# A change to a kernel

A Trainium2 kernel in raw Bass. Each change is traced through the code before it is run; then its result is given, and at the end why.

## The inputs

The reference program's inputs, by name, type and shape:

~~~text
x: float32 [64, 32, 256]
ctx_1024: float32 [64, 257, 128]
mask_BxS2_bf1: bool [64, 257]
L0_xattn_Wq: float32 [256, 2048]
L0_xattn_Wk: float32 [128, 1024]
L0_xattn_Wv: float32 [128, 1024]
L0_xattn_Wo: float32 [2048, 256]
L0_attn_Wqkv_w: float32 [768, 256]
L0_attn_Wqkv_b: float32 [768]
L0_attn_out_w: float32 [256, 256]
L0_attn_out_b: float32 [256]
L0_ffn_router_w: float32 [64, 256]
L0_ffn_w_gate: float32 [64, 256, 96]
L0_ffn_w_up: float32 [64, 256, 96]
L0_ffn_w_down: float32 [64, 96, 256]
L1_xattn_Wq: float32 [256, 2048]
L1_xattn_Wk: float32 [128, 2048]
L1_xattn_Wv: float32 [128, 2048]
L1_xattn_Wo: float32 [2048, 256]
L1_xattn_gq: float32 [128]
L1_xattn_gk: float32 [128]
L1_attn_wq_codes: float32 [256, 2048]
L1_attn_wq_scales: float32 [8, 2048]
L1_attn_bq: float32 [2048]
L1_attn_wk_codes: float32 [256, 2048]
L1_attn_wk_scales: float32 [8, 2048]
L1_attn_bk: float32 [2048]
L1_attn_wv_codes: float32 [256, 2048]
L1_attn_wv_scales: float32 [8, 2048]
L1_attn_bv: float32 [2048]
L1_attn_wo_codes: float32 [2048, 256]
L1_attn_wo_scales: float32 [64, 256]
L1_attn_bo: float32 [256]
L1_ffn_gate_w: float32 [256, 8]
L1_ffn_fc1_w: float32 [8, 256, 256]
L1_ffn_fc1_b: float32 [8, 256]
L1_ffn_fc2_w: float32 [8, 256, 256]
L1_ffn_fc2_b: float32 [8, 256]
L1_ffn_alpha: float32 [8]
~~~

## The kernel

This version passes the check below. Parts that the changes do not touch are left out, as marked.

~~~python
from contextlib import ExitStack
import concourse.bass as bass
from concourse import mybir
ALU = mybir.AluOpType
ACT = mybir.ActivationFunctionType
F32 = mybir.dt.float32
U32 = mybir.dt.uint32
AX_X = mybir.AxisListType.X
P = 128
B, T, D = 64, 32, 256
S2, DC = 257, 128
H, HD = 16, 128
KVH = 8
AH, AD = 16, 16
# ... lines 15 to 17 left out
NC = D // P
NT = B * T // P
BT = P // T
# ... lines 21 to 24 left out
FOLDED = NC * P + D
# ... lines 26 to 28 left out
PAIR = S2 + (S2 - 1) // P * DC
NOWHERE = SLOTS
class Chain:
    def __init__(self, eng, sem, base=0, passed=None):
        self.eng, self.sem, self.base, self.passed, self.n = eng, sem, base, passed, 0
    def __call__(self, ins, alone=False):
# ... lines 35 to 39 left out
def apart(eng, passed):
    eng.sem_inc(passed, 1)
class Scope:
    def __init__(self, nc, ctx, name):
        self.nc, self.ctx, self.name, self.sems = nc, ctx, name, []
    def sb(self, name, shape, dt=F32):
        return self.ctx.enter_context(self.nc.sbuf_tensor(f"{self.name}_{name}", shape, dt))
    def ps(self, name, shape=(P, 512), dt=F32):
        return self.ctx.enter_context(self.nc.psum_tensor(f"{self.name}_{name}_ps", list(shape), dt))
    def sem(self, name):
        handle = self.ctx.enter_context(self.nc.semaphore(f"{self.name}_{name}"))
        self.sems.append(handle)
        return handle
# ... lines 53 to 62 left out
def begin(nc, I, x_sb, ident, folded):
    with ExitStack() as ctx:
        sc = Scope(nc, ctx, "in")
        QUARTERS = 4
        HQ, KVQ = H // QUARTERS, KVH // QUARTERS
# ... lines 68 to 71 left out
        x_loaded, padded, zeroed, made = sc.sem("x_loaded"), sc.sem("padded"), sc.sem("zeroed"), sc.sem("made")
# ... lines 73 to 76 left out
        def _(sp):
            for q in range(QUARTERS):
                cols, kv_cols, heads = (slice(q * n, (q + 1) * n) for n in (HQ * HD, KVQ * HD, HQ))
# ... lines 80 to 86 left out
        def _(pe):
            def turn(h):
                if h % HQ == 0:
                    pe.wait_ge(loaded[h // HQ], 64)
                if h > 1:
                    pe.wait_ge(wT_ready, h - 1)
                ps, kv = turned_ps[h % 2], slice(h // 2 * HD, (h // 2 + 1) * HD)
                for c in range(NC):
                    pe.transpose(ps[:, c * P:(c + 1) * P], wq[:, c, h * HD:(h + 1) * HD], ident[:, :])
                pe.transpose(ps[:, 2 * P:3 * P], wk[:, kv], ident[:, :])
                pe.transpose(ps[:, 3 * P:4 * P], wv[:, kv], ident[:, :]).then_inc(turned, 1)
            def product(h):
# ... lines 99 to 101 left out
                w, ps = wT[:, h % 2], prod_ps[h % 2]
# ... lines 103 to 112 left out
        def _(dve):
            dve.memset(x_sb[:, NT:, :], 0.0).then_inc(padded, 1)
            dve.wait_ge(padded, 1)
            for h in range(H):
# ... lines 117 to 119 left out
                w, ps = wT[:, h % 2], turned_ps[h % 2]
# ... lines 121 to 136 left out
class KeyNorms:
    NQ = H * HD // 512
    HQ = H // NQ
    PAIR = 2
    def __init__(self, sc, ident, ctxT, wk, stats, sums, rk_dram, chunks, banks=NQ, spans=(), groups=()):
        self.ident, self.ctxT, self.wk, self.stats, self.sums, self.rk_dram = ident, ctxT, wk, stats, sums, rk_dram
# ... lines 143 to 169 left out
    def turn(self, pe, j):
        a, b = self.groups[j]
        pe.wait_ge(self.inverted, j + 1)
        if j:
            pe.wait_ge(self.rk_kept, j)
        for c in range(a, b):
            n = self.rows(c)
            ins = pe.transpose(self.rk_ps[0:H, (c - a) * P:(c - a) * P + n], self.sums[0:n, c, :], self.ident[0:n, 0:n])
        ins.then_inc(self.rk_turned, 1)
# ... lines 179 to 202 left out
    def stat(self, dve, c, q):
        n, m = self.rows(c), self.order[c] * self.NQ + q
        dve.wait_ge(self.keyed, m + 1)
        for p in range(self.HQ // self.PAIR):
            heads = slice(p * self.PAIR * HD, (p + 1) * self.PAIR * HD)
# ... lines 208 to 251 left out
def cross_attention(nc, I, layer, x_sb, ident, ctxT, folded, spare, rk_dram, last_cols, pairs, slots_all=None,
                    weights_all=None, slot_out=None, after=None):
    with ExitStack() as ctx:
        sc = Scope(nc, ctx, f"xa{layer}")
        G = 2
        NB = G * BT
        R = H * T // P
        HR = H // R
        ST = NB * R
        ITERS = NT // G
        N = G * P
        HP = H // 2
        RING, SCALES = (8, 4) if layer else (4, 2)
        ROWS = 8
        CTX_AHEAD = 4
        EARLY, EXP_AHEAD = 2, 4
        SR, AHEAD, ROWS_AT_ONCE = (10, 6, 2) if layer else (8, 4, 1)
        KB = S2 // P
# ... lines 270 to 287 left out
        top = sc.sb("top", [P, SR])
        total, share = sc.sb("total", [P, SR]), sc.sb("share", [P, SR])
        probsT = sc.sb("probsT", [P, 2, KB, H * T])
        mixT = sc.sb("mixT", [P, H, N])
# ... lines 292 to 311 left out
        score_ps = [sc.ps(f"score{n}") for n in range(2)]
        probsT_ps = [sc.ps(f"probsT{n}") for n in range(2)]
        mix_ps = [sc.ps(f"mix{n}") for n in range(2)]
# ... lines 315 to 318 left out
        passed, act_passed, pool_passed = sc.sem("passed"), sc.sem("act_passed"), sc.sem("pool_passed")
# ... lines 320 to 329 left out
        n_made, n_squared, n_summed, rows_ready = sc.sem("n_made"), sc.sem("n_squared"), sc.sem("n_summed"), sc.sem("rows_ready")
        bias_ready = sc.sem("bias_ready")
        scored, exped = sc.sem("scored"), sc.sem("exped")
        weighed, shifted = sc.sem("weighed"), sc.sem("shifted")
        probs_ready, turned, turned_kept = sc.sem("probs_ready"), sc.sem("turned"), sc.sem("turned_kept")
        mixed = sc.sem("mixed")
# ... lines 336 to 398 left out
        def _(pe):
# ... lines 400 to 444 left out
            def turn(i, s):
                pe.wait_ge(probs_ready, i * ST + s + 1)
                pe.wait_ge(turned_kept, i * ST + max(s - 1, 0))
                for k in range(KB):
                    ins = pe.transpose(probsT_ps[s % 2][:, k * P:(k + 1) * P], probs[:, s % SR, k * P:(k + 1) * P], ident[:, :])
                ins.then_inc(turned, 1)
            def mix(i, m):
                b, half, k = m // (2 * KB), m // KB % 2, m % KB
                if k == 0:
                    pe.wait_ge(turned_kept, i * ST + (b * R + (half + 1) * (R // 2)))
                    if half == 0:
                        pe.wait_ge(mix_kept, i * NB + max(b - 1, 0))
                        if layer == 0:
                            pe.wait_ge(keys_ready, i * NB + b + 1)
                cols = slice(half * (H * T // 2), (half + 1) * (H * T // 2))
                ins = pe.matmul(mix_ps[b % 2][:, cols], keys[:, b % RING, k, :], probsT[:, b % 2, k, cols],
                                start=(k == 0), stop=(k == KB - 1))
                if half == 1 and k == KB - 1:
                    ins.then_inc(mixed, 1)
# ... lines 464 to 538 left out
        def _(act):
# ... lines 540 to 553 left out
            def exp(i, s):
# ... lines 555 to 561 left out
                act.activation(probs[:, s % SR, :], probs[:, s % SR, :], ACT.Exp, bias=least,
                               scale=scale, accum_out=total[:, col]).then_inc(exped, 1)
            def keep_turned(i, s):
                b, r = s // R, s % R
                if r == 0:
                    act.wait_ge(mixed, i * NB + max(b - 1, 0) + RING)
# ... lines 568 to 571 left out
            def keep_mix(i, b):
                if b == 0:
                    act.wait_ge(projected, i * G)
                act.wait_ge(mixed, i * NB + b + 1 + RING)
# ... lines 576 to 580 left out
            def iteration(i, last):
# ... lines 582 to 599 left out
                if layer == 1:
                    act.wait_ge(rows_ready, i + 2)
# ... lines 602 to 608 left out
            if layer == 1:
                act.wait_ge(rows_ready, 1)
# ... lines 611 to 618 left out
        def _(dve):
            FIRST = 1 + EXP_AHEAD // ROWS_AT_ONCE
            LINKS = 1 + ST // ROWS_AT_ONCE
# ... lines 622 to 629 left out
            def normalize(g):
                dve.wait_ge(rstd_ready, g + 1)
                dve.wait_ge(x_turned, g)
                for t in range(G):
                    dve.tensor_scalar(xn[:, t, :], x_sb[:, bass.ds(g * G + t, 1), :], mv[:, t, 0:1], rstd[:, t:t + 1],
                                      ALU.subtract, ALU.mult).then_inc(normed, 1)
# ... lines 636 to 641 left out
            def keep_queries(g, more=False):
                for hp in range(1, HP, 2):
                    dve.wait_ge(q_made, g * HP + hp + 1)
                    dve.tensor_copy(qT[:, :, 2 * hp:2 * hp + 2, :].rearrange("p b h t -> p h b t"),
                                    misc_ps[1][:, :].rearrange("p (h b t) -> p h b t", h=2, t=T)).then_inc(q_kept_dve, 1)
# ... lines 647 to 649 left out
            def weigh(i, s):
# ... lines 651 to 656 left out
                else:
                    if s == 0:
                        dve.wait_ge(rows_ready, i + 1)
# ... lines 660 to 663 left out
                dve.wait_ge(scored, i * ST + s + 1)
                apart(dve, passed)
                dve.tensor_tensor_reduce(out=probs[:, s % SR, :], in0=score_ps[s % 2][:, 0:S2], in1=other, scale=1.0,
                                         scalar=start, op0=op, op1=pick, accum_out=top[:, col]).then_inc(weighed, 1)
            def shift_rows(i, first):
                b, r, cols = first // R, first % R, slice(first % SR, first % SR + ROWS_AT_ONCE)
                dve.wait_ge(weighed, i * ST + (first + ROWS_AT_ONCE + PRE))
                apart(dve, passed)
                dve.scalar_tensor_tensor(out=shift[:, cols], in0=top[:, cols], scalar=-1.0,
                                         in1=row_scale[:, b // BT, b % BT, r:r + ROWS_AT_ONCE], op0=ALU.mult, op1=ALU.mult
                                         ).then_inc(shifted, 1)
# ... lines 675 to 679 left out
            def share_out(i, first, link):
                dve.wait_ge(exped, i * ST + (first + ROWS_AT_ONCE))
                cols = slice(first % SR, first % SR + ROWS_AT_ONCE)
# ... lines 683 to 686 left out
            def add(i, t):
                dve.wait_ge(projected, i * G + t + 1)
                tile = x_sb[:, bass.ds(i * G + t, 1), :].rearrange("p a d -> p (a d)")
                dve.tensor_tensor(tile, tile, misc_ps[t][:, 0:D], ALU.add).then_inc(added, 1)
            def take(j, n):
# ... lines 692 to 697 left out
                dve.scalar_tensor_tensor(out=tile, in0=got[:, t, k, :], scalar=weights_all[:, bass.ds(((j + 1) * G + t) * K0 + k, 1)],
                                         in1=tile, op0=ALU.mult, op1=ALU.add).then_inc(taken[t], 1)
# ... lines 700 to 740 left out
            if layer == 0:
                dve.wait_ge(rows_loaded, 16)
                dve.tensor_reduce(any_row[:, :], mask_rows[:, :], AX_X, ALU.max).then_inc(any_ready, 1)
                dve.wait_ge(any_ready, 1)
                dve.tensor_scalar(any_diag[:, :], ident[0:B, 0:B], any_row[:, 0:1], None, ALU.mult).then_inc(any_ready, 1)
            normalize(0)
            if layer == 0:
# ... lines 748 to 750 left out
                dve.tensor_copy(last_cols[:, :], score_ps[0][:, 0:B])
                dve.tensor_copy(every_last, score_ps[0][:, 0:B]).then_inc(last_kept, 1)
# ... lines 753 to 758 left out
                dve.tensor_tensor(last_ctx[:, :], every_last, any_key[:, :], ALU.mult).then_inc(last_ready, 1)
# ... lines 760 to 766 left out
            assert link.n == FIRST, link.n
            with dve.Fori(0, ITERS - 2 if layer else ITERS - 1) as i:
# ... lines 769 to 773 left out
        def _(pool):
            LINKS = 1 + NB if layer == 0 else 1 + 2
            FIRST = 1 if layer == 0 else 1 + 2
            def norm_scale(g, link):
                pool.wait_ge(var_ready, g + 1)
                apart(pool, pool_passed)
                link(pool.tensor_scalar(rstd[:, :], mv[:, :, 1], LN_EPS, None, ALU.add))
                pool.tensor_tensor(rstd[:, :], rstd[:, :], minus_half[:, 0:G], ALU.pow).then_inc(rstd_ready, 1)
            def mask_bias(i, b, link):
                pool.wait_ge(bias_ready, i * NB + b)
                pool.wait_ge(weighed, (i * NB + b) * R)
                apart(pool, pool_passed)
                link(pool.tensor_copy(valid[:, :], mask[:, bass.ds(i * NB + b, 1), :].rearrange("p a s -> p (a s)")),
                     alone=True)
                pool.tensor_scalar(bias[:, b % 2, :], valid[:, :], 1.0, -1e30, ALU.subtract, ALU.mult
                                   ).then_inc(bias_ready, 1)
            def less_last(i, b):
                pool.wait_ge(keys_loaded[b % ROWS], i * (LOADS * NB // ROWS) + LOADS * (b // ROWS + 1))
                pool.wait_ge(mixed, i * NB + (b + 1))
                pool.wait_ge(keys_stored[b % RING], i * (16 * NB // RING) + 16 * (b // RING + 1))
                apart(pool, pool_passed)
                pool.tensor_tensor(keys[:, b % RING], rows[:, b % ROWS], last_key[:, b % ROWS, :].unsqueeze(1).broadcast_to([P, KB, DC]), ALU.subtract
                                   ).then_inc(keys_ready, 1)
            def row_scales(g, link):
                flat = q_rms[:, :, :].rearrange("p g h -> p (g h)")
                pool.wait_ge(n_summed, g * (G * NQ) + G * NQ)
                apart(pool, pool_passed)
                link(pool.tensor_scalar(flat, q_sum[:, :, :].rearrange("p g h -> p (g h)"), 1.0 / HD, LN_EPS,
                                        ALU.mult, ALU.add))
                link(pool.tensor_tensor(flat, flat, minus_half[:, :], ALU.pow), alone=True)
                for b in range(BT):
                    for j in range(HR):
                        ins = pool.tensor_scalar(
                            row_scale[j * T:(j + 1) * T, :, b, :],
                            q_rms[b * T:(b + 1) * T, :, :].rearrange("p g (r j) -> p g r j", j=HR)[:, :, :, j],
                            SCALE, None, ALU.mult)
                ins.then_inc(rows_ready, 1)
                pool.wait_ge(rows_ready, g + 1)
                apart(pool, pool_passed)
            def iteration(i, last, more):
                link = Chain(pool, pool_chain, i * LINKS + FIRST, pool_passed)
                for b in range(NB):
# ... lines 816 to 824 left out
                    if more:
                        if b:
                            pool.wait_ge(mixed, i * NB + (RING + b))
                            apart(pool, pool_passed)
# ... lines 829 to 833 left out
                assert last or link.n == LINKS, link.n
            def next_places(g):
                if not isinstance(g, int) or g > 1:
                    for t in range(G):
                        pool.wait_ge(taken[t], (g - 1) * K0)
                apart(pool, pool_passed)
                pool.tensor_copy(places[:, :, :], slots_all[:, bass.ds(g * G, G), :]).then_inc(placed, 1)
                pool.wait_ge(placed, g)
                apart(pool, pool_passed)
# ... lines 843 to 863 left out
            assert link.n == FIRST, link.n
            with pool.Fori(0, ITERS - 2 if layer else ITERS - 1) as i:
# ... lines 866 to 873 left out
def key_scales(ctxT):
    R = H * T // P
# ... lines 876 to 878 left out
    return dve.bn_aggr(mv[:, :], stats[:, :])
def rstd_of(pool, mv, rstd, minus_half, link):
    link(pool.tensor_scalar(rstd[:, :], mv[:, 1:2], LN_EPS, None, ALU.add))
    return pool.tensor_tensor(rstd[:, :], rstd[:, :], minus_half[:, :], ALU.pow)
def per_head(x, n=T):
    return x.unsqueeze(2).broadcast_to([P, H, n])
def self_attention(nc, I, x_sb, ident, folded, wk_next, router, slot_rows, slot_out):
# ... lines 886 to 926 stand in the diff
            sp.dma_start(out_rows[:, :, :], I["L0_attn_out_w"].rearrange("(c p) d -> p c d", p=P)).then_inc(loaded, 16)
            with nc.allow_non_contiguous_dma(reason="one bias per partition"):
                sp.dma_start(bias_qkv[:, :], I["L0_attn_Wqkv_b"].rearrange("(c p) -> p c", p=P)).then_inc(loaded, 16)
            sp.dma_start(bias_out[:, :], I["L0_attn_out_b"].partition_broadcast(P)).then_inc(loaded, 16)
            sp.dma_start(wk_next[:, :], I["L1_xattn_Wk"]).then_inc(ahead_loaded, 16)
            sp.dma_start(router[:, :], I["L0_ffn_router_w"]).then_inc(ahead_loaded, 16)
            zeros = x_sb[:, NT:, :].rearrange("p a d -> p (a d)")
# ... lines 934 to 940 left out
        def _(pe):
# ... lines 942 to 955 left out
            def project_v(n, odd):
                pe.wait_ge(v_kept, n)
                for c in range(NC):
                    ins = pe.matmul(v_ps[:, 0:D], xnT[:, odd, c, :], wT[:, c, 2 * D:3 * D], start=(c == 0), stop=(c == NC - 1))
                ins.then_inc(v_made, 1)
            def score(n, odd):
                pe.wait_ge(heads_ready, NC * n + NC)
                pe.wait_ge(qk_kept, 2 * NC * (n + 1))
# ... lines 964 to 981 stand in the diff
                for c in range(NC):
                    ins = pe.matmul(out_ps[:, 0:D], mixT[:, c, :], outT[:, c, :], start=(c == 0), stop=(c == NC - 1))
                ins.then_inc(projected, 1)
            pe.wait_ge(loaded, 64)
            for m in range(3 * NC + NC):
                if m > 1:
                    pe.wait_ge(w_kept, m - 1)
                src = w_rows[:, m, :] if m < 3 * NC else out_rows[:, m - 3 * NC, :]
                for c in range(NC):
# ... lines 991 to 997 stand in the diff
            turn_x(1)
            project_qk(1, 1)
            score(0, 0)
            turn_x(2)
# ... lines 1002 to 1017 stand in the diff
                act.wait_ge(x_turned, n + 1)
                act.activation(xnT[:, odd, :, :], turn_ps[:, 0:D].rearrange("p (c t) -> p c t", c=NC), ACT.Copy).then_inc(xnT_ready, 1)
            def keep_qk(n, odd):
                act.wait_ge(qk_made, n + 1)
                for m in range(2 * NC):
# ... lines 1023 to 1054 stand in the diff
            keep_xnT(1, 1)
            keep_qk(1, 1)
# ... lines 1057 to 1079 stand in the diff
                dve.wait_ge(rstd_ready, n + 1)
# ... lines 1081 to 1103 stand in the diff
                stats_of(n, link)
# ... lines 1105 to 1124 stand in the diff
        def _(pool):
            pool.memset(minus_half[:, :], -0.5).then_inc(half_set, 1)
            pool.memset(head_mask[:, :], 1.0).then_inc(mask_step, 1)
            pool.wait_ge(mask_step, 1)
            pool.affine_select(out=head_mask[:, :], in_=head_mask[:, :], compare_op=ALU.is_ge, fill=0.0, base=0,
                               pattern=[[-AD, HC]], channel_multiplier=1).then_inc(mask_step, 1)
            pool.wait_ge(mask_step, 2)
# ... lines 1132 to 1137 stand in the diff
                pool.wait_ge(var_ready, n + 1)
                apart(pool, passed)
                rstd_of(pool, mv, rstd, minus_half, link).then_inc(rstd_ready, 1)
            def add_bias(n):
                pool.wait_ge(normed, n + 1)
                apart(pool, passed)
                pool.tensor_tensor(tile_of(n), tile_of(n), bias_out[:, :], ALU.add).then_inc(based, 1)
# ... lines 1145 to 1155 stand in the diff
            scale_of(2)
            mask_keys(1, 1)
            scale_of(3)
            pool.wait_ge(loaded, 64)
            add_bias(0)
            def turn(n, odd):
                mask_keys(n + 1, 1 - odd)
                scale_of(n + 3)
                add_bias(n)
            turns(pool, turn)
            add_bias(NT - 1)
def route(nc, I, x_sb, ident, router, slots_all, weights_all, slot_rows, norms_of, w_in, w_out, next_loads):
    with ExitStack() as ctx:
        sc = Scope(nc, ctx, "rt")
# ... lines 1170 to 1174 left out
        prob, rest, chosen, before = (sc.sb(n, [P, E0]) for n in ("prob", "rest", "chosen", "before"))
        gate, code, picked = sc.sb("gate", [P, E0]), sc.sb("code", [P, E0]), sc.sb("picked", [P, K0, E0])
        top, best, scale = sc.sb("top", [P, 1]), sc.sb("best", [P, K0]), sc.sb("scale", [P, 4])
# ... lines 1178 to 1181 left out
        turn_ps, logit_ps, place_ps = sc.ps("turn"), sc.ps("logit"), sc.ps("place")
        w_turned, w_kept = sc.sem("w_turned"), sc.sem("w_kept")
        const_step, consts_ready = sc.sem("const_step"), sc.sem("consts_ready")
        passed, dve_chain, pool_chain = sc.sem("passed"), sc.sem("dve_chain"), sc.sem("pool_chain")
        var_ready, rstd_ready, normed = sc.sem("var_ready"), sc.sem("rstd_ready"), sc.sem("normed")
        x_turned, xnT_ready, routed = sc.sem("x_turned"), sc.sem("xnT_ready"), sc.sem("routed")
        shifted, exped, chosen_ready, gate_ready, counted = (sc.sem(n) for n in (
            "shifted", "exped", "chosen_ready", "gate_ready", "counted"))
# ... lines 1190 to 1200 left out
        def _(pe):
            for c in range(NC):
                ins = pe.transpose(turn_ps[:, c * E0:(c + 1) * E0], router[:, c * P:(c + 1) * P], ident[0:E0, 0:E0])
            ins.then_inc(w_turned, 1)
            pe.wait_ge(w_kept, 1)
# ... lines 1206 to 1212 left out
            def logits(n):
                pe.wait_ge(xnT_ready, n + 1)
                if n:
                    pe.wait_ge(exped, n)
# ... lines 1217 to 1241 left out
        def _(act):
            act.wait_ge(w_turned, 1)
            act.activation(routerT[:, :, :], turn_ps[:, 0:NC * E0].rearrange("p (c e) -> p c e", c=NC), ACT.Copy).then_inc(w_kept, 1)
            def keep_xnT(n):
# ... lines 1246 to 1248 left out
                act.activation(xnT[:, :, :], turn_ps[:, 0:D].rearrange("p (c t) -> p c t", c=NC), ACT.Copy).then_inc(xnT_ready, 1)
            def exp(n):
                act.wait_ge(shifted, n + 1)
                if n:
                    act.wait_ge(gate_ready, n)
                act.activation(prob[:, :], logit_ps[:, 0:E0], ACT.Exp, bias=top[:, 0:1], accum_out=scale[:, 0:1]).then_inc(exped, 1)
# ... lines 1255 to 1264 left out
        def _(dve):
            link = Chain(dve, dve_chain, 0, passed)
# ... lines 1267 to 1271 left out
            def normalize(n):
# ... lines 1273 to 1275 left out
                dve.tensor_scalar(xn[:, n % RING, :], x_sb[:, n, :], mv[:, n % 2, 0:1], rstd[:, n % 2:n % 2 + 1],
                                  ALU.subtract, ALU.mult).then_inc(normed, 1)
            def shift(n):
                dve.wait_ge(routed, n + 1)
                dve.tensor_reduce(top[:, :], logit_ps[:, 0:E0], AX_X, ALU.max, negate=True).then_inc(shifted, 1)
            def choose(n):
                dve.wait_ge(exped, n + 1)
                link(dve.reciprocal(scale[:, 1:2], scale[:, 0:1]))
                link(dve.tensor_scalar(prob[:, :], prob[:, :], scale[:, 1:2], None, ALU.mult), alone=True)
# ... lines 1285 to 1287 left out
                link(dve.tensor_reduce(scale[:, 2:3], best[:, :], AX_X, ALU.add))
                link(dve.tensor_scalar(scale[:, 2:3], scale[:, 2:3], 1e-20, None, ALU.add))
                link(dve.reciprocal(scale[:, 3:4], scale[:, 2:3]))
                dve.tensor_scalar(gate[:, :], prob[:, :], scale[:, 3:4], None, ALU.mult).then_inc(gate_ready, 1)
            def place(n):
# ... lines 1293 to 1295 left out
                link(dve.scalar_tensor_tensor(out=picked[:, 0, :], in0=place_ps[:, 0:E0], scalar=float(CAP), in1=chosen[:, :],
                                              op0=ALU.is_le, op1=ALU.mult))
# ... lines 1298 to 1383 left out
def expert_loads(eng, I, w_in, w_out):
    def loads(t, loaded):
        both, u = slice(2 * t, 2 * t + 2), t % EXPERT_RING
        for g, name in enumerate(("L0_ffn_w_gate", "L0_ffn_w_up")):
            eng.dma_start(w_in(u, g), I[name].rearrange("e (p j) f -> p e (j f)", j=NC)[:, both, :]).then_inc(loaded, 16)
# ... lines 1389 to 1392 left out
def experts(nc, I, ident, slot_rows, slot_out, norms_of, w_in, w_out, part_in):
    with ExitStack() as ctx:
        sc = Scope(nc, ctx, "ex")
        BUF = EXPERT_RING
        TURNS = E0 // 2
        PAIR = 2
# ... lines 1399 to 1409 left out
        turn_ps, mid_ps, out_ps = sc.ps("turn"), sc.ps("mid"), sc.ps("out")
# ... lines 1411 to 1416 left out
        out_made, out_kept, passed = sc.sem("out_made"), sc.sem("out_kept"), sc.sem("passed")
# ... lines 1418 to 1439 left out
        def _(pe):
            def turn(t):
                pe.wait_ge(rows_loaded[t % BUF], t // BUF * 16 + 16)
                if t:
                    pe.wait_ge(rowsT_ready, t)
                if t > 1:
                    pe.wait_ge(hiddenT_ready, t - 1)
                for j in range(NC):
                    ins = pe.transpose(turn_ps[:, j * P:(j + 1) * P], rows[:, t % BUF, j:D:NC], ident[:, :])
                ins.then_inc(turned, 1)
            def middle(t):
# ... lines 1451 to 1455 left out
                for e in range(PAIR):
                    own = slice(e * CAP, (e + 1) * CAP)
# ... lines 1458 to 1466 left out
            def finish(t):
# ... lines 1468 to 1470 left out
                for e in range(PAIR):
                    own = slice(e * CAP, (e + 1) * CAP)
# ... lines 1473 to 1567 left out
def bridge(nc, I, x_sb, ident, ctxT, slots_all, weights_all, slot_out, wk, wv, wo, gains, norms_of, folded, wq):
    with ExitStack() as ctx:
        sc = Scope(nc, ctx, "br")
# ... lines 1571 to 1582 left out
        passed, added = sc.sem("passed"), [sc.sem(f"added{u}") for u in range(G)]
# ... lines 1584 to 1592 left out
        def _(pe):
            def turn_head(h):
                at, ps = slice(h * HD, (h + 1) * HD), turned_ps[h % 2]
# ... lines 1596 to 1635 left out
        def _(dve):
# ... lines 1637 to 1645 left out
            def keep_turned(h):
                w, ps = wT[:, h % 2], turned_ps[h % 2]
# ... lines 1648 to 1652 left out
            def add(k, t):
                if k == 0:
                    dve.wait_ge(gathered[t], 16 * K0)
                else:
                    dve.wait_ge(added[t], k)
                dve.scalar_tensor_tensor(out=x_sb[:, t, :], in0=got[:, t, k, :], scalar=weights_all[:, t * K0 + k:t * K0 + k + 1],
                                         in1=x_sb[:, t, :], op0=ALU.mult, op1=ALU.add).then_inc(added[t], 1)
# ... lines 1660 to 1679 left out
        sc = Scope(nc, ctx, "moe")
        wq = spare[:, :].rearrange("p (c n) -> p c n", c=NC)
        stats, sums = sc.sb("kn_stats", [P, ROUTE_CHUNKS, 2, 2, 6]), sc.sb("kn_sums", [P, ALL_CHUNKS, H])
# ... lines 1683 to 1704 left out
class fp4_weights:
    def __init__(self, I, big, spare):
        self.I = I
# ... lines 1708 to 1716 left out
    def piece(self, name, g):
        chunks, cols = self.place(name, g)
# ... lines 1719 to 1722 left out
    def load_codes(self, sp, name, g, loaded):
        chunks, cols = self.place(name, g)
        sp.dma_start(self.piece(name, g), self.I[f"L1_attn_{name}_codes"].rearrange("(c p) n -> p c n", p=P)[:, chunks, cols]
                     ).then_inc(loaded, 16)
    def load_scales(self, sp, m, loaded):
        PARTS = P // FP4_ROWS
        name, g = self.pieces[m]
        chunks, cols = self.place(name, g)
# ... lines 1731 to 1734 left out
def self_attention_fp4(nc, I, x_sb, ident, weights, ahead):
    with ExitStack() as ctx:
        sc = Scope(nc, ctx, "sa1")
# ... lines 1738 to 1745 left out
        blocks, top, total = sc.sb("blocks", [P, H, T]), sc.sb("top", [P, H]), sc.sb("total", [P, H])
        probsT, mixT = sc.sb("probsT", [P, H, P]), sc.sb("mixT", [P, H, P])
        score_ps = sc.ps("score", [P, H, T])
        work_ps = [sc.ps(f"work{b}", [P, G, P]) for b in range(2)]
        turn_ps, out_ps = sc.ps("turn"), sc.ps("out")
        codes_loaded, scaled = sc.sem("codes_loaded"), sc.sem("scaled")
        scales_loaded = [sc.sem(f"scales_loaded{j}") for j in range(SCALE_SLOTS)]
        loaded, zeroed, half_set, ahead_loaded = sc.sem("loaded"), sc.sem("zeroed"), sc.sem("half_set"), sc.sem("ahead_loaded")
        passed, dve_chain, pool_chain = sc.sem("passed"), sc.sem("dve_chain"), sc.sem("pool_chain")
        var_ready, rstd_ready, normed = sc.sem("var_ready"), sc.sem("rstd_ready"), sc.sem("normed")
        x_turned, xnT_ready = sc.sem("x_turned"), sc.sem("xnT_ready")
        q_made, q_kept, k_made, k_kept, v_made, v_kept = (sc.sem(n) for n in (
            "q_made", "q_kept", "k_made", "k_kept", "v_made", "v_kept"))
        scored, shifted, exped, probsT_ready = (sc.sem(n) for n in ("scored", "shifted", "exped", "probsT_ready"))
        mixed, mix_kept, projected, added = (sc.sem(n) for n in ("mixed", "mix_kept", "projected", "added"))
# ... lines 1761 to 1775 left out
        def _(pe):
# ... lines 1777 to 1822 left out
            def mix(n, last):
                pe.wait_ge(probsT_ready, n + 1)
                pe.wait_ge(v_kept, NG * n + NG)
                for g in range(NG):
                    if g >= 2:
                        pe.wait_ge(mix_kept, NG * n + g - 1)
                    elif not last:
                        pe.wait_ge(k_kept if g else q_kept, NG * n + 2 * NG)
                    for j in range(G):
                        h = g * G + j
                        ins = pe.matmul(work_ps[g % 2][:, j, :], v[:, h * HD:(h + 1) * HD], probsT[:, h, :],
                                        start=True, stop=True)
                    ins.then_inc(mixed, 1)
            def project_out(n):
                pe.wait_ge(mix_kept, NG * n + NG)
                pe.wait_ge(added, n)
                for h in range(H):
                    ins = pe.matmul(out_ps[:, 0:D], mixT[:, h, :], wo[:, h, :], start=(h == 0), stop=(h == H - 1))
                ins.then_inc(projected, 1)
# ... lines 1842 to 1897 left out
        def _(dve):
            LINKS = 6
# ... lines 1900 to 1919 left out
            def divide(n, link):
                dve.wait_ge(exped, n + 1)
                link(dve.tensor_reduce(total[:, :], blocks[:, :, :], AX_X, ALU.add))
                link(dve.reciprocal(total[:, :], total[:, :]))
                link(dve.tensor_tensor(blocks[:, :, :], blocks[:, :, :], per_head(total[:, :]), ALU.mult))
# ... lines 1925 to 1935 left out
            def add(n, link):
                link(dve.tensor_tensor(tile_of(n), tile_of(n), bias_out[:, :], ALU.add))
                dve.wait_ge(projected, n + 1)
                dve.tensor_tensor(tile_of(n), tile_of(n), out_ps[:, 0:D], ALU.add).then_inc(added, 1)
# ... lines 1940 to 1999 left out
def dense_experts(nc, I, x_sb, ident, out, w):
    with ExitStack() as ctx:
        sc = Scope(nc, ctx, "ff1")
        GT = 2
# ... lines 2004 to 2014 left out
        prob, top, total = sc.sb("prob", [P, GT, E1]), sc.sb("top", [P, GT]), sc.sb("total", [P, GT])
# ... lines 2016 to 2019 left out
        turn_ps = sc.ps("turn", [P, NC, GT, P])
# ... lines 2021 to 2024 left out
        pair_set, half_set = sc.sem("pair_set"), sc.sem("half_set")
        passed, dve_chain, pool_chain = sc.sem("passed"), sc.sem("dve_chain"), sc.sem("pool_chain")
        var_ready, rstd_ready, normed = sc.sem("var_ready"), sc.sem("rstd_ready"), sc.sem("normed")
        x_turned, xnT_ready, routed, shifted, exped = (sc.sem(n) for n in (
            "x_turned", "xnT_ready", "routed", "shifted", "exped"))
# ... lines 2030 to 2048 left out
            def turn(g, p):
                pe.wait_ge(normed, (g + 1) * GT)
                pe.wait_ge(xnT_ready, g)
                for c in range(NC):
                    for t in range(GT):
                        ins = pe.transpose(turn_ps[:, c, t, :], xn[:, t, c * P:(c + 1) * P], ident[:, :])
                ins.then_inc(x_turned, 1)
# ... lines 2056 to 2181 left out
            def add(g, p, e):
                k = g * STEPS + e
                dve.wait_ge(out_made, k + 1)
                for t in range(GT):
                    if e:
                        dve.wait_ge(added, k * GT + t - 1)
                    else:
                        dve.wait_ge(based, g * GT + t + 1)
                    dve.scalar_tensor_tensor(out=tile_of(g * GT + t), in0=out_ps[e % 2][:, t, :], scalar=weight[:, p, t, e:e + 1],
                                             in1=tile_of(g * GT + t), op0=ALU.mult, op1=ALU.add).then_inc(added, 1)
# ... lines 2192 to 2221 left out
        sc = Scope(nc, ctx, "all")
        x_sb, ident = sc.sb("x", [P, NT + 2, D]), sc.sb("ident", [P, P])
# ... lines 2224 to 2232 left out
            ctxT, folded = big, sc.sb("folded", [P, H, FOLDED])
# ... lines 2234 to 2274 left out
~~~

## The check

Each version is built for the chip and then run in the instruction-level simulator with its race detector on. The run must end, and the outputs must be finite and agree with the reference within bounds. A version can fail by a data race, a semaphore race, a deadlock, NaN or inf, wrong values, a read of memory that it has not written, or a refusal by the build. The simulator fills memory that was never written with NaN and refuses most reads of bytes that still belong to an earlier tile. The race detector takes semaphore waits and drains, with what follows from them, as order. Queue order serves between TensorE's matmuls and transposes, except in the row-tile case below; on another engine it does not order a compute instruction's write after an earlier compute instruction's read, whatever the distance. It also counts as data races, when nothing orders them, two engines on one PSUM bank and 32-partition quadrant, reads included; two matmuls from different row tiles of one tiling mode into one bank and quadrant; and two Pool instructions in which different Q7 cores both read or both write the same 16 partitions, the cores being counted from each operand's start partition. A wait on an engine's compute instruction covers its earlier compute instructions. Most reads of SBUF or PSUM bytes last written under another tensor's name are refused, padding included.

## Change 1, to the kernel above

~~~diff
--- before.py
+++ after.py
@@ -886,41 +886,49 @@
     with ExitStack() as ctx:
         sc = Scope(nc, ctx, "sa0")
         HC = AH // NC
-        HEAD_STEP = P + AD
+        SCORES = NC * BT * (P // 32)
         w_rows, out_rows = sc.sb("w_rows", [P, 3 * NC, D]), sc.sb("out_rows", [P, NC, D])
         wT, outT = sc.sb("wT", [P, NC, 3 * D]), sc.sb("outT", [P, NC, D])
         bias_qkv, bias_out = sc.sb("bias_qkv", [P, 3 * NC]), sc.sb("bias_out", [P, D])
         head_mask = sc.sb("head_mask", [P, HC])
+        ROWS = 32
+        PAIR = ROWS // AD
+        own_mask = sc.sb("own_mask", [P, PAIR])
         stats, mv, rstd, minus_half = sc.sb("stats", [P, 6]), sc.sb("mv", [P, 2]), sc.sb("rstd", [P, 1]), sc.sb("minus_half", [P, 1])
         xn, xnT = sc.sb("xn", [P, D]), sc.sb("xnT", [P, 2, NC, P])
         qkT = sc.sb("qkT", [P, 2, 2 * NC, P])
-        k_heads, probsT = (folded[:, n * H // 2:(n + 1) * H // 2, :].rearrange("p (o x) (y n) -> p o (x y) n", o=2, n=P)
-                           for n in range(2))
-        v_heads = sc.sb("v_heads", [P, 2, NC, HC * HEAD_STEP])
-        blocks, top, total = sc.sb("blocks", [P, 2, AH, T]), sc.sb("top", [P, AH]), sc.sb("total", [P, AH])
-        flips = sc.sb("flips", [P, AH, T])
-        mixT = sc.sb("mixT", [P, NC, P])
+        k_heads = sc.sb("k_heads", [P, 2, NC * PAIR, P])
+        v_rows = sc.sb("v_rows", [P, 2, D])
+        blocks, top, total = sc.sb("blocks", [P, 2, AH, T]), sc.sb("top", [P, AH]), sc.sb("total", [P, 2, AH])
+        flips = sc.sb("flips", [P, 2, AH, T])
+        mix_rows, mixT = sc.sb("mix_rows", [P, D]), sc.sb("mixT", [P, NC, P])
         score_ps = [sc.ps(f"score{n}", [P, AH, T]) for n in range(2)]
         turn_ps, qk_ps, v_ps, mix_ps, out_ps = sc.ps("turn"), sc.ps("qk"), sc.ps("v"), sc.ps("mix"), sc.ps("out")
+        mixT_ps = sc.ps("mixT")
         loaded, mask_step = sc.sem("loaded"), sc.sem("mask_step")
-        w_turned, w_kept, zeroed, half_set = sc.sem("w_turned"), sc.sem("w_kept"), sc.sem("zeroed"), sc.sem("half_set")
+        w_turned, w_kept, half_set = sc.sem("w_turned"), sc.sem("w_kept"), sc.sem("half_set")
         passed, dve_chain, pool_chain = sc.sem("passed"), sc.sem("dve_chain"), sc.sem("pool_chain")
         var_ready, rstd_ready, normed = sc.sem("var_ready"), sc.sem("rstd_ready"), sc.sem("normed")
         x_turned, xnT_ready = sc.sem("x_turned"), sc.sem("xnT_ready")
         qk_made, qk_kept, heads_ready = sc.sem("qk_made"), sc.sem("qk_kept"), sc.sem("heads_ready")
         v_made, v_kept, scored, based = sc.sem("v_made"), sc.sem("v_kept"), sc.sem("scored"), sc.sem("based")
-        shifted, exped, flipped, probsT_ready = sc.sem("shifted"), sc.sem("exped"), sc.sem("flipped"), sc.sem("probsT_ready")
+        shifted, exped, flipped = sc.sem("shifted"), sc.sem("exped"), sc.sem("flipped")
+        rows_ready, mix_turned = sc.sem("rows_ready"), sc.sem("mix_turned")
         mixed, mixT_ready, projected, added = sc.sem("mixed"), sc.sem("mixT_ready"), sc.sem("projected"), sc.sem("added")
         ahead_loaded, cleared = sc.sem("ahead_loaded"), sc.sem("cleared")
         block = sc.block()
         TURNS = NT - 2
         assert TURNS % 2 == 0
+        def behind(n):
+            return not isinstance(n, int) or n >= 0
         def tile_of(n):
             return x_sb[:, bass.ds(n, 1), :].rearrange("p a d -> p (a d)")
         def turns(eng, turn):
-            with eng.Fori(0, TURNS // 2) as i:
-                turn(i * 2 + 1, 1)
+            turn(1, 1)
+            with eng.Fori(0, TURNS // 2 - 1) as i:
                 turn(i * 2 + 2, 0)
+                turn(i * 2 + 3, 1)
+            turn(TURNS, 0)
         @block.sync
         def _(sp):
             sp.dma_start(w_rows[:, :, :], I["L0_attn_Wqkv_w"].rearrange("(c p) d -> p c d", p=P)).then_inc(loaded, 16)
@@ -964,18 +972,29 @@
                 if not isinstance(n, int) or n > 1:
                     pe.wait_ge(shifted, n - 1)
                 for c in range(NC):
+                    for j in range(P // ROWS):
+                        own, heads = slice(j * ROWS, (j + 1) * ROWS), slice(c * HC + j * PAIR, c * HC + (j + 1) * PAIR)
+                        for b in range(BT):
+                            q = slice(b * T, (b + 1) * T)
+                            pe.matmul(score_ps[odd][q, heads, :], qkT[own, odd, c, q],
+                                      k_heads[own, odd, c * PAIR:(c + 1) * PAIR, q], start=True, stop=True).then_inc(scored, 1)
+            def mix(n, odd):
+                pe.wait_ge(flipped, n + 1)
+                pe.wait_ge(v_kept, n + 1)
+                pe.wait_ge(rows_ready, n)
+                for h in range(AH):
+                    cols = slice(h * AD, (h + 1) * AD)
                     for b in range(BT):
                         q = slice(b * T, (b + 1) * T)
-                        pe.matmul(score_ps[odd][q, c * HC:(c + 1) * HC, :], qkT[:, odd, c, q],
-                                  k_heads[:, odd, c * HC:(c + 1) * HC, q], start=True, stop=True).then_inc(scored, 1)
-            def mix(n, odd):
-                pe.wait_ge(probsT_ready, BT * n + BT)
-                pe.wait_ge(v_kept, n + 1)
-                for h in range(AH):
-                    c, j = h // HC, h % HC
-                    ins = pe.matmul(mix_ps[:, c * P:(c + 1) * P], v_heads[:, odd, c, j * P:(j + 1) * P], probsT[:, odd, h, :],
-                                    start=(j == 0), stop=(j == HC - 1))
-                ins.then_inc(mixed, 1)
+                        ins = pe.matmul(mix_ps[q, cols], flips[q, odd, h, :], v_rows[q, odd, cols], start=True, stop=True)
+                        if h == AH - 1:
+                            ins.then_inc(mixed, 1)
+            def turn_mix(n):
+                pe.wait_ge(rows_ready, n + 1)
+                pe.wait_ge(mixT_ready, n)
+                for c in range(NC):
+                    ins = pe.transpose(mixT_ps[:, c * P:(c + 1) * P], mix_rows[:, c * P:(c + 1) * P], ident[:, :])
+                ins.then_inc(mix_turned, 1)
             def project_out(n):
                 pe.wait_ge(mixT_ready, n + 1)
                 pe.wait_ge(added, n)
@@ -991,7 +1010,6 @@
                     ins = pe.transpose((turn_ps, mix_ps)[m % 2][:, c * P:(c + 1) * P], src[:, c * P:(c + 1) * P], ident[:, :])
                 ins.then_inc(w_turned, 1)
             pe.wait_ge(w_kept, 4 * NC)
-            pe.wait_ge(zeroed, 2)
             turn_x(0)
             project_qk(0, 0)
             project_v(0, 0)
@@ -1002,16 +1020,24 @@
             project_v(1, 1)
             def turn(n, odd):
                 project_qk(n + 1, 1 - odd)
+                if behind(n - 2):
+                    turn_mix(n - 2)
                 score(n, odd)
                 turn_x(n + 2)
                 mix(n - 1, 1 - odd)
                 project_v(n + 1, 1 - odd)
-                project_out(n - 1)
+                if behind(n - 2):
+                    project_out(n - 2)
             turns(pe, turn)
             score(NT - 1, 1)
-            for n in (NT - 2, NT - 1):
-                mix(n, n % 2)
-                project_out(n)
+            turn_mix(NT - 3)
+            mix(NT - 2, 0)
+            project_out(NT - 3)
+            turn_mix(NT - 2)
+            mix(NT - 1, 1)
+            project_out(NT - 2)
+            turn_mix(NT - 1)
+            project_out(NT - 1)
         @block.scalar
         def _(act):
             def keep_xnT(n, odd):
@@ -1023,32 +1049,24 @@
                     act.activation(qkT[:, odd, m, :], qk_ps[:, m * P:(m + 1) * P], ACT.Identity, bias=bias_qkv[:, m:m + 1]
                                    ).then_inc(qk_kept, 1)
             def keep_v(n, odd):
+                if not isinstance(n, int) or n > 1:
+                    act.wait_ge(mixed, BT * (n - 1))
                 act.wait_ge(v_made, n + 1)
-                ins = act.activation(v_heads[:, odd, :, :].rearrange("p c (j s) -> p c j s", s=HEAD_STEP)[:, :, :, 0:AD],
-                                     v_ps[:, 0:D].rearrange("p (c j a) -> p c j a", c=NC, j=HC), ACT.Copy)
-                ins.then_inc(v_kept, 1)
+                act.activation(v_rows[:, odd, :], v_ps[:, 0:D], ACT.Copy).then_inc(v_kept, 1)
             def exp(n, odd):
                 act.wait_ge(shifted, n + 1)
                 act.activation(blocks[:, odd, :, :], blocks[:, odd, :, :], ACT.Exp, scale=float(AD) ** -0.5).then_inc(exped, 1)
-            def spread(n, odd):
-                act.wait_ge(flipped, n + 1)
-                if not isinstance(n, int) or n > 1:
-                    act.wait_ge(mixed, n - 1)
-                for b in range(BT):
-                    q = slice(b * T, (b + 1) * T)
-                    act.activation(probsT[q, odd, :, q], flips[q, :, :], ACT.Copy).then_inc(probsT_ready, 1)
             def keep_mixT(n):
                 act.wait_ge(projected, n)
-                act.wait_ge(mixed, n + 1)
+                act.wait_ge(mix_turned, n + 1)
                 for c in range(NC):
-                    ins = act.activation(mixT[:, c, :], mix_ps[:, c * P:(c + 1) * P], ACT.Identity,
+                    ins = act.activation(mixT[:, c, :], mixT_ps[:, c * P:(c + 1) * P], ACT.Identity,
                                          bias=bias_qkv[:, 2 * NC + c:2 * NC + c + 1])
                 ins.then_inc(mixT_ready, 1)
             for m in range(4 * NC):
                 act.wait_ge(w_turned, m + 1)
                 dst = wT[:, :, m * P:(m + 1) * P] if m < 3 * NC else outT[:, :, (m - 3 * NC) * P:(m - 3 * NC + 1) * P]
                 act.activation(dst, (turn_ps, mix_ps)[m % 2][:, 0:D].rearrange("p (c t) -> p c t", c=NC), ACT.Copy).then_inc(w_kept, 1)
-            act.wait_ge(zeroed, 2)
             keep_xnT(0, 0)
             keep_qk(0, 0)
             keep_v(0, 0)
@@ -1057,23 +1075,22 @@
             keep_xnT(2, 0)
             exp(0, 0)
             keep_v(1, 1)
-            spread(0, 0)
             def turn(n, odd):
                 keep_qk(n + 1, 1 - odd)
+                if behind(n - 2):
+                    keep_mixT(n - 2)
                 keep_xnT(n + 2, odd)
                 exp(n, odd)
-                keep_mixT(n - 1)
                 keep_v(n + 1, 1 - odd)
-                spread(n, odd)
             turns(act, turn)
+            keep_mixT(NT - 3)
             exp(NT - 1, 1)
             keep_mixT(NT - 2)
-            spread(NT - 1, 1)
             keep_mixT(NT - 1)
         @block.vector
         def _(dve):
-            LINKS = 5
-            FIRST = 8
+            LINKS = 4
+            FIRST = 7
             def stats_of(n, link):
                 row_stats(dve, tile_of(n), stats, mv, link).then_inc(var_ready, 1)
             def normalize(n):
@@ -1081,23 +1098,29 @@
                 dve.wait_ge(x_turned, n)
                 dve.tensor_scalar(xn[:, :], tile_of(n), mv[:, 0:1], rstd[:, 0:1], ALU.subtract, ALU.mult).then_inc(normed, 1)
             def shift(n, odd, link):
-                dve.wait_ge(scored, NC * BT * (n + 1))
+                dve.wait_ge(scored, SCORES * (n + 1))
                 link(dve.tensor_reduce(top[:, :], score_ps[odd][:, :, :], AX_X, ALU.max))
+                if not isinstance(n, int) or n > 1:
+                    dve.wait_ge(flipped, n - 1)
                 dve.tensor_tensor(blocks[:, odd, :, :], score_ps[odd][:, :, :], per_head(top[:, :]), ALU.subtract).then_inc(shifted, 1)
-            def divide(n, odd, link):
+            def flip(n, odd, link):
+                if not isinstance(n, int) or n > 1:
+                    dve.wait_ge(mixed, BT * (n - 1))
+                    dve.wait_ge(rows_ready, n - 1)
                 dve.wait_ge(exped, n + 1)
-                link(dve.tensor_reduce(total[:, :], blocks[:, odd, :, :], AX_X, ALU.add))
-                link(dve.reciprocal(total[:, :], total[:, :]))
-                link(dve.tensor_tensor(blocks[:, odd, :, :], blocks[:, odd, :, :], per_head(total[:, :]), ALU.mult))
-                dve.wait_ge(probsT_ready, BT * n)
-                dve.transpose(flips[:, :, :], blocks[:, odd, :, :]).then_inc(flipped, 1)
+                dve.transpose(flips[:, odd, :, :], blocks[:, odd, :, :]).then_inc(flipped, 1)
+                link(dve.tensor_reduce(total[:, odd, :], blocks[:, odd, :, :], AX_X, ALU.add))
+                link(dve.reciprocal(total[:, odd, :], total[:, odd, :]))
+            def divide(n, odd):
+                dve.wait_ge(mix_turned, n)
+                dve.wait_ge(mixed, BT * (n + 1))
+                dve.tensor_tensor(mix_rows[:, :].rearrange("p (h a) -> p h a", h=AH),
+                                  mix_ps[:, 0:D].rearrange("p (h a) -> p h a", h=AH),
+                                  per_head(total[:, odd, :], AD), ALU.mult).then_inc(rows_ready, 1)
             def add(n):
                 dve.wait_ge(based, n + 1)
                 dve.wait_ge(projected, n + 1)
                 dve.tensor_tensor(tile_of(n), tile_of(n), out_ps[:, 0:D], ALU.add).then_inc(added, 1)
-            dve.memset(probsT[:, :, :, :], 0.0).then_inc(zeroed, 1)
-            dve.memset(v_heads[:, :, :, :], 0.0).then_inc(zeroed, 1)
-            dve.wait_ge(zeroed, 2)
             dve.wait_ge(loaded, 64)
             link = Chain(dve, dve_chain, 0, passed)
             for n in range(3):
@@ -1105,20 +1128,25 @@
                 normalize(n)
             shift(0, 0, link)
             stats_of(3, link)
-            divide(0, 0, link)
+            flip(0, 0, link)
             assert link.n == FIRST, link.n
             def turn(n, odd):
                 link = Chain(dve, dve_chain, (n - 1) * LINKS + FIRST, passed)
                 normalize(n + 2)
                 shift(n, odd, link)
                 stats_of(n + 3, link)
-                divide(n, odd, link)
-                add(n - 1)
+                flip(n, odd, link)
+                divide(n - 1, 1 - odd)
+                if behind(n - 2):
+                    add(n - 2)
                 assert link.n == LINKS, link.n
             turns(dve, turn)
             link = Chain(dve, dve_chain, TURNS * LINKS + FIRST, passed)
             shift(NT - 1, 1, link)
-            divide(NT - 1, 1, link)
+            flip(NT - 1, 1, link)
+            divide(NT - 2, 0)
+            add(NT - 3)
+            divide(NT - 1, 1)
             add(NT - 2)
             add(NT - 1)
         @block.gpsimd
@@ -1132,6 +1160,15 @@
             pool.affine_select(out=head_mask[:, :], in_=head_mask[:, :], compare_op=ALU.is_ge, fill=0.0, base=AD - 1,
                                pattern=[[AD, HC]], channel_multiplier=-1).then_inc(mask_step, 1)
             pool.wait_ge(mask_step, 3)
+            for k in range(PAIR):
+                pool.tensor_tensor(own_mask[:, k:k + 1], head_mask[:, k:k + 1], head_mask[:, PAIR + k:PAIR + k + 1], ALU.add
+                                   ).then_inc(mask_step, 1)
+            for j in range(2, HC // PAIR):
+                pool.wait_ge(mask_step, 3 + PAIR * (j - 1))
+                for k in range(PAIR):
+                    pool.tensor_tensor(own_mask[:, k:k + 1], own_mask[:, k:k + 1], head_mask[:, j * PAIR + k:j * PAIR + k + 1], ALU.add
+                                       ).then_inc(mask_step, 1)
+            pool.wait_ge(mask_step, 3 + PAIR * (HC // PAIR - 1))
             pool.wait_ge(half_set, 1)
             def scale_of(n):
                 link = Chain(pool, pool_chain, n, passed)
@@ -1145,11 +1182,11 @@
             def mask_keys(n, odd):
                 for c in range(NC):
                     if not isinstance(n, int) or n > 1:
-                        pool.wait_ge(scored, n - 1)
+                        pool.wait_ge(scored, SCORES * (n - 1))
                     pool.wait_ge(qk_kept, 2 * NC * n + NC + c + 1)
-                    pool.tensor_tensor(k_heads[:, odd, c * HC:(c + 1) * HC, :],
-                                       qkT[:, odd, NC + c, :].unsqueeze(1).broadcast_to([P, HC, P]),
-                                       head_mask[:, :].unsqueeze(2).broadcast_to([P, HC, P]), ALU.mult).then_inc(heads_ready, 1)
+                    pool.tensor_tensor(k_heads[:, odd, c * PAIR:(c + 1) * PAIR, :],
+                                       qkT[:, odd, NC + c, :].unsqueeze(1).broadcast_to([P, PAIR, P]),
+                                       own_mask[:, :].unsqueeze(2).broadcast_to([P, PAIR, P]), ALU.mult).then_inc(heads_ready, 1)
             scale_of(0)
             scale_of(1)
             mask_keys(0, 0)
~~~

### Trace

1. Hunks in order.
   - Allocations: `SCORES`, `own_mask`, own `k_heads` [P,2,4,P], `v_rows`, two-slot `total` and `flips`, `mix_rows`, `mixT_ps`. Gone are `probsT`, `v_heads`, `HEAD_STEP`, and the semaphores `zeroed` and `probsT_ready`. New semaphores are `rows_ready` and `mix_turned`.
   - `turns`: first and last turn peeled, loop of `TURNS // 2 - 1`.
   - PE `score`: per c, j, b a matmul over 32 contraction rows. PE `mix`: 16 × 4 matmuls of 32 rows. `turn_mix` is new. The wait on `zeroed` goes, and the turn order and tail change.
   - ACT: `keep_v` writes `v_rows`, `spread` goes, `keep_mixT` reads `mixT_ps`.
   - DVE: `flip` and `divide` are split, `LINKS` is 4, `FIRST` is 7, the memsets go.
   - Pool: `own_mask` is built, and `mask_keys` writes 2 head slots per c and waits `SCORES * (n - 1)`.

2. Space. PSUM has `score0`, `score1` ([P,16,32] fp32 = 2048 bytes, one bank each), then turn, qk, v, mix, out, and now mixT: 8 banks of 8. In SBUF the removed `v_heads` held 2·2·8·144·4 = 18432 bytes. The additions are `k_heads` 4096, `v_rows` 2048, one more `flips` slot 2048, `mix_rows` 1024, and a few dozen bytes. The total shrinks.

3. Pool mask. After `pool.wait_ge(mask_step, 3)` the k loop raises it to 5. j=2 waits 3+2·1=5 and raises to 7, j=3 waits 7 and raises to 9, and the last wait is 3+2·3=9. Are the values right? `head_mask[p,h]` is 1 for 16h ≤ p < 16h+16, so `own_mask[p,k]` is 1 where (p//16)%2 = k. Head c·8+2j+k lives on rows 32j+16k of chunk c, which matches `heads = slice(c * HC + j * PAIR, ...)`. All operands start at partition 0, so each Q7 core stays on its own partitions.

4. `mask_keys` counts. Two `heads_ready` increments per n; `score` waits 2n+2. `scored` rises NC·(P/32)·BT = 2·4·4 = 32 per n and `SCORES` is 2·4·4 = 32. Pool at n=2 waits 32, that is score(0) complete, before it rewrites slot 0. `shift(0)` waits 32 as well. The counts agree.

5. `score` operands. For c=0, j=0, b=0: lhsT `qkT[0:32, 0, 0, 0:32]` has K=32, M=32; rhs `k_heads[0:32, 0, 0:2, 0:32]` has N=64; output is `score_ps[0][0:32, 0:2, :]`. The row start is 32j and the column start 32b, each among 0/32/64/96, so the operands are legal.

6. Which array tile does each use? The Trainium skill's TensorE page takes the row tile from where lhsT and rhs start in SBUF, and the column tile from where the output starts in PSUM. The issue order for c=0 is (row 0; cols 0,32,64,96), then (row 32; cols 0,32,64,96), then rows 64 and 96. The output for j=0,b=0 is partitions 0:32, heads 0:2 of `score_ps[0]`; for j=1,b=0 it is partitions 0:32, heads 2:4 of the same tensor. Both lie in one bank and quadrant 0, while the row tiles are 0 and 32 and the tiling mode is 32×32 for both.

7. Does anything order those two? Between them stand only the matmuls for b=1..3 of j=0. `score` waits `heads_ready`, `qk_kept`, and for n>1 `shifted`, all before the loops. Each matmul has `.then_inc(scored, 1)`, but PE never waits on `scored`; the waits are on DVE and Pool. Queue order is what remains, and the check excludes it across row tiles. The PSUM page of the Trainium skill says different row tiles may not access one bank at once, that software must synchronise them, and that two such writes to one bank × quadrant raised the collision error, at 4 or more columns per matmul; here there are 64. Disjoint columns do not help, since the guard is by bank and quadrant. The old version read all 128 rows (`qkT[:, odd, c, q]`), so it had no separate row tiles. This is a conflict on the first call, `score(0, 0)`, and in every later one.

8. `mix`: `mix_ps[q, cols]` from `flips[q, ...]` and `v_rows[q, ...]`. Row tile b always meets column tile b, so quadrant b of the bank receives row tile b only, and queue order serves. Each is a single `start=True, stop=True`, so clearing bits loses nothing. `mixed` rises by 4 at h=15, one per tile, each covering its own tile's earlier matmuls. `divide` waits 4(n+1).

9. Turns. NT=16, TURNS=14: turn(1), loop i=0..5 gives turns 2..13, then turn(14). `behind(-1)` is false at n=1; at n=2 the index is a loop expression with value 0, true. At n=2 PE `turn_mix(0)` waits `rows_ready` 1, made by `divide(0, 0)` in DVE turn 1 after `mixed` 4, which comes from `mix(0, 0)` in PE turn 1. That mix waits `flipped` 1 (the prologue's flip(0)), `v_kept` 1, and `rows_ready` 0.

10. Middle, n=6. PE `turn_mix(4)` needs `rows_ready` 5, from divide(4) in DVE turn 5, which waits `mix_turned` 4 (turn_mix(3), PE turn 5, ahead of mix(4)). ACT keep_mixT(4) waits `mix_turned` 5 and `projected` 4 (project_out(3), PE turn 5). flip(6) waits `mixed` 20 (mix(4)) and `rows_ready` 5. keep_v(7) waits `mixed` 24, mix(5) in PE turn 6, ahead of project_v(7). No cycle.

11. Tail. PE: score(15), turn_mix(13), mix(14), project_out(13), turn_mix(14), mix(15), project_out(14), turn_mix(15), project_out(15). DVE: shift(15), flip(15), divide(14), add(13), divide(15), add(14), add(15). divide(15) waits `mix_turned` 15, met by turn_mix(14). It closes.

12. Links and reuse. `divide` had three links and `flip` has two, so `LINKS` 5→4 and `FIRST` 8→7 agree. `flips[odd]` is rewritten after `mixed` 4(n-1), i.e. mix(n-2) done. `total[:, odd]` is rewritten after `rows_ready` n-1, i.e. divide(n-2) done. `blocks[odd]` is rewritten after `flipped` n-1; the later read by the sum is followed by the chain. The removed memsets covered only `probsT` and `v_heads`, which nothing now reads. `v_rows` and `mix_rows` are fully written before being read.

13. Values: the transpose gives [key, head, query] blocks, `flips.T @ v` gives query rows, and the division by `total` per query row and head is applied afterwards. Mathematically sound.

14. Weighing. Waits, counts, space and algebra hold. The fault in step 7 is met at the first score of the layer on every schedule, since no wait separates j=0 from j=1 on one quadrant of `score_ps[0]`. The forecast is a data race between matmuls of different row tiles in one PSUM bank and quadrant.

Verdict before the run: it fails with a data race (chance of passing: 4 in 100).

### Result

The version failed with a data race.

~~~text
PsumBankConflict: PSUM bank conflict (core 0): PE WRITE(sa0_score0_ps) and the earlier PE WRITE(sa0_score0_ps) both use PSUM bank 0, partitions 0-31, and nothing orders them: the earlier instruction is PE instruction #1849 and engine PE is only synchronized with PE instructions through #1840. PSUM collision: two Tensor Engine matmuls from different row tiles (stationary operands at SBUF partitions 0 and 32, tiling mode 32x32) write the same PSUM bank quadrant (partitions 0-31 and 0-31) without ordering. The PE array runs different row tiles of one tiling mode concurrently; on trn2 this is NRT error 1004 (PSUM_COLLISION) at 4 or more fp32 columns per matmul and silently wrong sums at 1-2 columns.
Prior Instruction I-3643 :  PE Matmult wait:S[sa0_qk_kept]>=4 out=[dt.float32@sa0_score0_ps_set:[[512, 32], [1, 64]]] in=[dt.float32@sa0_k_heads_set:[[1024, 32], [128, 2], [1, 32]], dt.float32@sa0_qkT_set:[[1024, 32], [1, 32]]] start_tensor_calc=True stop_tensor_calc=True tile_size=(32, 32) tile_position=(0, 0)  update:S[sa0_scored]++1
Current Instruction I-3647 :  PE Matmult out=[dt.float32@sa0_score0_ps_set+64:[[512, 32], [1, 64]]] in=[dt.float32@sa0_k_heads_set+32768:[[1024, 32], [128, 2], [1, 32]], dt.float32@sa0_qkT_set+32768:[[1024, 32], [1, 32]]] start_tensor_calc=True stop_tensor_calc=True tile_size=(32, 32) tile_position=(32, 0)  update:S[sa0_scored]++1
~~~

## Trying a fix

Step 7 found it: I-3643 (row tile 0) and I-3647 (row tile 32) both write `sa0_score0_ps`, bank 0, partitions 0-31, while PE is synchronized only through #1840. A wait on `scored` is needed before every `(c, j)` group, the step from `c` 0 to `c` 1 included.

~~~diff
--- before.py
+++ after.py
@@ -975,4 +975,5 @@
                     for j in range(P // ROWS):
                         own, heads = slice(j * ROWS, (j + 1) * ROWS), slice(c * HC + j * PAIR, c * HC + (j + 1) * PAIR)
+                        pe.wait_ge(scored, SCORES * n + BT * (c * (P // ROWS) + j))
                         for b in range(BT):
                             q = slice(b * T, (b + 1) * T)
~~~

Before group `(c, j)`, PE has issued `SCORES * n + 4 * (4 * c + j)` increments of `scored`, exactly the count now waited for, so the previous row tile is complete and the wait cannot block forever. Counts seen by DVE and Pool stay the same, and no space is added. In `mix` each quadrant meets one row tile only. What remains is a second fault that the first one hid, in the reordered turns or in lines left out. Chance of passing: 85 in 100.

The patched version passed the check.

The patched version passes, so `score`, the new mask and `mix` hold together in the simulator; it was not run on a chip. The patch cures the fault, giving up overlap between the row tiles of `score`; those of `mix` may still overlap. "before every `(c, j)` group" is too wide: at `(0, 0)` the wait adds order that is not needed, since `score_ps[odd]` was last written at n-2, ordered by `shifted`, and for n below 2 `score` has not written it before. No other printed place needs mending.

## Why change 1 failed

The rule is in the check and on the Trainium skill's PSUM page: different row tiles of one tiling mode need synchronisation on one bank and quadrant, and disjoint columns do not help. Before the change `score` contracted over all 128 rows, `qkT[:, odd, c, q]`, so it had no separate row tiles and queue order served. A chip is at risk too: the page measured error 1004 at four or more fp32 columns.

The trace in hindsight. The forecast of the trace was right, and step 7 decided it on the operands of steps 5 and 6. Recounted: 32 increments of `scored` per n, `FIRST` 7 and `LINKS` 4, eight PSUM banks, 18432 bytes removed with `v_heads`, and turns 2 to 13 in the loop. The link counts and the chain's protection of `blocks` in step 12 rest partly on `Chain` and `row_stats`, whose bodies are not printed.

The patched version adds one line and keeps the mask, the counts, the turn order, the tail and the tiling of `mix`. Its pass supports steps 3, 4 and 8 to 13 in the simulator, though only together. The values of `own_mask` are now covered, since wrong ones would spoil the outputs.

To carry over. When a change cuts a matmul's contraction into slices on separate row tiles (32 rows each here), list for each PSUM bank and quadrant which operand start partitions write it; two different row tiles of one tiling mode there must be ordered by waits, direct or through another engine, or by an explicit drain, even on disjoint columns, while tiles paired so that row tile b writes only quadrant b do not meet.
